# A change to a kernel

A Trainium2 kernel in raw Bass. Each change is traced through the code before it is run; then its result is given, and at the end why.

## The inputs

From the reference program:

~~~python
kernel_name = 'mk_adj_resnorm_d2_adj_512_050c91'
_drawn_inputs = setup_inputs
def setup_inputs(seed: int = 0):
    np.random.seed(seed)
    _w = jnp.asarray
    def _rec_inputs():
        import jax
        import jax.numpy as jnp
        _gk = jax.random.key(seed)
        x = -0.0002928 + 1 * jax.random.normal(jax.random.fold_in(_gk, 1), (3327, 512), jnp.float32)
        _a = jax.random.bernoulli(jax.random.fold_in(_gk, 2), 0.00961827, (3327, 3327))
        _af = _a.astype(jnp.float32)
        adj = _af
        return x, adj
    x, adj = _rec_inputs()
    def _L0_gnn_setup():
        import jax, jax.numpy as jnp
        import numpy as np
        N = 8192
        D = 512
        L = 2
        NEG_SLOPE = 0.01
        def _gat_layer(x, W, adj):
            proj = x @ W
            Wh, Ws = jnp.split(proj, 2, axis=-1)
            scores = Wh @ Ws.T
            a = jax.nn.softmax(scores, axis=-1) * adj
            out = a @ Wh
            out = out + x
            return jax.nn.leaky_relu(out, NEG_SLOPE)
        key = jax.random.key(seed)
        k1, k2, k3 = jax.random.split(key, 3)
        inputs = jax.random.normal(k1, (N, D), dtype=jnp.float32)
        adj = jax.random.randint(k2, (N, N), 0, 2).astype(jnp.float32)
        W_stack = jax.random.normal(k3, (L, D, 2 * D), dtype=jnp.float32) * (1.0 / np.sqrt(D))
        return {'inputs': inputs, 'adj': adj, 'W_stack': W_stack}
    _L0_gnn_all = _L0_gnn_setup()
    _L0_gnn_in = {k: v for k, v in _L0_gnn_all.items() if k in ('W_stack', )}
    del _L0_gnn_all
    def _L1_gnn_setup():
        import jax, jax.numpy as jnp
        import numpy as np
        def _bin_sign(v):
            return jnp.sign(v)
        def _bin_sign_z(v):
            return jnp.maximum(jnp.sign(v), 0.0)
        key = jax.random.key(seed)
        k1, k2, k3 = jax.random.split(key, 3)
        N, D_IN, D_OUT = (8192, 512, 512)
        x = jax.random.normal(k1, (N, D_IN), dtype=jnp.float32)
        support = jax.random.uniform(k2, (N, N), dtype=jnp.float32)
        weight = jax.random.normal(k3, (D_OUT, D_IN), dtype=jnp.float32)
        return {'x': x, 'support': support, 'weight': weight}
    _L1_gnn_all = _L1_gnn_setup()
    _L1_gnn_in = {k: v for k, v in _L1_gnn_all.items() if k in ('weight', )}
    del _L1_gnn_all
    return {
        "x": x,
        "adj": adj,
        "L0_gnn_W_stack": _L0_gnn_in["W_stack"],
        "L1_gnn_weight": _L1_gnn_in["weight"],
    }
def setup_inputs(seed=0):
    import zlib
    import numpy as np
    out = dict(_drawn_inputs(seed))
    spreads = {}
    factors = {}
    for name, (base, spread) in spreads.items():
        noise = np.random.default_rng([zlib.crc32(name.encode()), seed]).standard_normal(out[name].shape)
        drawn = base * np.exp(spread * noise) if base else spread * noise
        out[name] = jnp.asarray(drawn.astype(out[name].dtype))
    for name, factor in factors.items():
        out[name] = (out[name] * factor).astype(out[name].dtype)
    return out
~~~

## The kernel

This version passes the check below. Parts that the changes do not touch are left out, as marked.

~~~python
import math
from contextlib import ExitStack
import concourse.bass as bass
from concourse import mybir
from concourse.alu_op_type import AluOpType as ALU
ACT = mybir.ActivationFunctionType
F32 = mybir.dt.float32
F32R = mybir.dt.float32r
F16 = mybir.dt.float16
BF16 = mybir.dt.bfloat16
U16 = mybir.dt.uint16
U32 = mybir.dt.uint32
AX_X = mybir.AxisListType.X
REDUCE_MAX = bass.bass_isa.ReduceOp.max
P = 128
HI, LO = 0, 1
BANK = 512
SLOPE = 0.01
# ... lines 19 to 53 left out
class Chain:
# ... lines 55 to 59 left out
    def link(self, instruction):
        self.done += 1
        instruction.then_inc(self.sem, 1)
        self.engine.wait_ge(self.sem, self.base + self.done)
def build(nc, N, x, adj, adj_t, w_stack, weight, out):
    NP, D = x.shape
    T = NP // P
    DC = D // P
    J = T // 2
    LAYERS = w_stack.shape[0]
    assert T == 4 * WIDE + 2 and D == BANK
    with ExitStack() as whole:
# ... lines 72 to 75 left out
        kept = {
# ... lines 77 to 81 left out
            "adj_low": keep("adj_low", [P, 2 * J * STEPS], F32),
        }
        sems = {name: sem(name) for name in (
            "w_loaded", "w_peak", "w_peak_all", "w_scale_ready", "w_hi", "w_split", "squared", "norm_peak", "norm_all",
            "norm_filled", "roots_ready", "row_scale_ready", "evict_ready", "x_hi", "x_lo", "rows_made", "rows_copied",
# ... lines 87 to 96 stand in the diff
        x_mid = nc.dram_tensor("x_mid", [NP, D], F32, kind="Internal").ap()
        centred = nc.dram_tensor("centred", [NP, D], F32, kind="Internal").ap()
        adj_t16 = nc.dram_tensor("adj_t16", list(adj_t.shape), BF16, kind="Internal").ap()
        products_kept = nc.dram_tensor("products_kept", [NP, D], F16, kind="Internal").ap()
        s_rows = nc.dram_tensor("s_rows", [J * P, 4 * D], F16, kind="Internal").ap()
        layer_in = x
        with ExitStack() as s:
            values = s.enter_context(nc.sbuf_tensor("values", [P, T, 2, D], F16))
            keys_t = s.enter_context(nc.sbuf_tensor("keys_t", [P, 2, 7, 2, 2 * WIDE * P], F16))
            keys_last = s.enter_context(nc.sbuf_tensor("keys_last", [P, 2, DC, 2 * P], F16))
            for layer in range(LAYERS):
                last = layer == LAYERS - 1
                layer_out = centred if last else x_mid
                project(nc, sems, layer, layer_in, w_stack, kept, values, keys_t, keys_last, s_rows, T, DC, D)
                attend(nc, sems, layer, layer_in, x, adj, layer_out, kept, values, keys_t, keys_last, s_rows,
                       weight, products_kept, adj_t, adj_t16, N, NP, T, DC, D, last)
                layer_in = x_mid
        binary_layer(nc, sem, centred, products_kept, adj_t, adj_t16, out, kept, T, DC, D)
# ... lines 115 to 117 left out
def project(nc, sems, layer, x_in, w_stack, kept, values, keys_t, keys_last, s_rows, T, DC, D):
    scales, norms2, row_scale, evict = (kept[n] for n in ("scales", "norms2", "row_scale", "evict"))
    (w_loaded, w_peak, w_peak_all, w_scale_ready, w_hi, w_split, squared, norm_peak, norm_all, norm_filled, roots_ready,
     row_scale_ready, evict_ready) = (
        sems[n] for n in ("w_loaded", "w_peak", "w_peak_all", "w_scale_ready", "w_hi", "w_split", "squared",
                          "norm_peak", "norm_all", "norm_filled", "roots_ready", "row_scale_ready", "evict_ready"))
    x_loaded, x_turned = sems["x_loaded"], sems["x_turned"]
    x_hi, x_lo, rows_made, rows_copied, keys_summed, queries_summed = (
        sems[n] for n in ("x_hi", "x_lo", "rows_made", "rows_copied", "keys_summed", "queries_summed"))
    keys_hi, keys_lo, values_hi, values_lo, sums_hi, sums_lo = (
        sems[n] for n in ("keys_hi", "keys_lo", "values_hi", "values_lo", "sums_hi", "sums_lo"))
    keys_turned, sums_stored = sems["keys_turned"], sems["sums_stored"]
    own = sems["project_chain"][layer]
    W2 = w_stack.shape[2]
    H = D // 2
    J = T // 2
    RING, X_RING = 4, 3
    first_pair, first_tile = layer * J, layer * T
# ... lines 136 to 144 left out
    with ExitStack() as s:
        def sb(name, shape, dt):
            return s.enter_context(nc.sbuf_tensor(f"{name}_p{layer}", shape, dt))
# ... lines 148 to 154 left out
        squares = kb[:].rearrange("p e (s b) n -> p (e s) (b n)", b=2)
# ... lines 156 to 161 left out
        x_rows = values[:].bitcast(F32).rearrange("p t h d -> p t (h d)")
# ... lines 163 to 165 left out
        with nc.Block() as block:
            @block.sync
            def _(sp):
                def load_x(i):
                    if i >= RING:
                        sp.wait_ge(load_sem(i), landed_load(i) - 16)
                    sp.dma_start(x_rows[:, 2 * i:2 * i + 2], pairs_in[i]).then_inc(load_sem(i), 16)
# ... lines 173 to 179 left out
                def turn_keys(i):
                    if i < J - 1:
                        for half, done in ((HI, keys_hi), (LO, keys_lo)):
                            sp.wait_ge(done, first_pair + i + 1)
                            sp.dma_start_transpose(
                                keys_t[:, half, :, :, i * P:(i + 1) * P].rearrange("p b c n -> p (b c) n"),
                                key_rows[:, half]).then_inc(keys_turned[half], 16)
                    else:
                        for half, done in ((HI, keys_hi), (LO, keys_lo)):
                            sp.wait_ge(done, first_pair + i + 1)
                            for two in (0, 1):
                                sp.dma_start_transpose(
                                    keys_last[:, half, :, two * P:(two + 1) * P],
                                    key_rows[:, half, two * D:(two + 1) * D]).then_inc(keys_turned[half], 16)
                def store_sums(i):
                    sp.wait_ge(sums_hi, first_pair + i + 1)
                    sp.wait_ge(sums_lo, first_pair + i + 1)
                    sp.dma_start(s_rows[i * P:(i + 1) * P, :],
                                 sum_rows[:].rearrange("p h n -> p (h n)")).then_inc(sums_stored, 16)
                sp.dma_start(w_raw, w_stack[layer].rearrange("(c p) n -> p c n", p=P)).then_inc(w_loaded, 16)
# ... lines 200 to 213 stand in the diff
                    sp.wait_ge(keys_turned[half], 16 * (J + 1) * (layer + 1))
                sp.wait_ge(sums_stored, 16 * J * (layer + 1))
            @block.gpsimd
            def _(pool):
                def sum_keys(i):
                    b = kb[:, i % 2]
                    pool.wait_ge(rows_copied, 4 * (first_pair + i) + 3)
                    if i >= 2:
                        pool.wait_ge(keys_lo, first_pair + i - 1)
                    done = 4 * (first_pair + i) - 4 * layer
                    pool.tensor_tensor(b[:, T1], b[:, B12], b[:, B11], ALU.subtract).then_inc(keys_summed, 1)
                    pool.tensor_tensor(b[:, T3], b[:, B22], b[:, B12], ALU.subtract).then_inc(keys_summed, 1)
                    pool.wait_ge(keys_summed, done + 1)
                    pool.tensor_tensor(b[:, T2], b[:, B22], b[:, T1], ALU.subtract).then_inc(keys_summed, 1)
                    pool.wait_ge(keys_summed, done + 3)
                    pool.tensor_tensor(b[:, T4], b[:, B21], b[:, T2], ALU.subtract).then_inc(keys_summed, 1)
                def sum_queries(i):
                    pool.wait_ge(rows_copied, 4 * (first_pair + i) + 4)
                    if i >= 1:
                        pool.wait_ge(sums_lo, first_pair + i)
                    done = 4 * (first_pair + i)
                    pool.tensor_tensor(vb[:, S1], vb[:, A21], vb[:, A22], ALU.add).then_inc(queries_summed, 1)
                    pool.tensor_tensor(vb[:, S3], vb[:, A11], vb[:, A21], ALU.subtract).then_inc(queries_summed, 1)
                    pool.wait_ge(queries_summed, done + 1)
                    pool.tensor_tensor(vb[:, S2], vb[:, S1], vb[:, A11], ALU.subtract).then_inc(queries_summed, 1)
                    pool.wait_ge(queries_summed, done + 3)
                    pool.tensor_tensor(vb[:, S4], vb[:, A12], vb[:, S2], ALU.subtract).then_inc(queries_summed, 1)
# ... lines 241 to 249 left out
            def _(act):
# ... lines 251 to 259 left out
                def copy_rows(t, side):
                    i, two = t // 2, t % 2
                    act.wait_ge(rows_made, 2 * (first_tile + t) + side + 1)
                    bank = p_rows[:, i % 2, 2 * two + side].rearrange("p (b n) -> p b n", n=H)
                    if side == 0:
                        if i >= 2:
                            act.wait_ge(keys_lo, first_pair + i - 1)
                        into = kb[:, i % 2, B11:B22] if two == 0 else kb[:, i % 2, B12:B22 + 1:3]
                        if i == J - 1 and two == 1:
                            into = kb[:, i % 2, B22:T2]
                    else:
                        if i >= 1:
                            act.wait_ge(queries_summed, 4 * (first_pair + i))
# ... lines 273 to 283 stand in the diff
                    if i >= 1:
                        act.wait_ge(keys_turned[HI], 16 * (layer * (J + 1) + i))
# ... lines 286 to 291 stand in the diff
                    act.activation(sum_rows[:, HI], vb[:, S1:].rearrange("p b n -> p (b n)"),
                                   ACT.Copy).then_inc(sums_hi, 1)
                if layer == 0:
                    for t in range(T):
# ... lines 296 to 298 left out
                        act.activation(squares[:, t % 8], x_rows[:, t], ACT.Square,
# ... lines 300 to 310 left out
                for t in range(X_RING):
                    halve_x(t)
                act.wait_ge(squared, T)
# ... lines 314 to 324 stand in the diff
                def halve_x(t):
                    dve.wait_ge(x_hi, first_tile + t + 1)
# ... lines 327 to 342 stand in the diff
                chain.link(dve.memset(exponent[:], EXPONENT_BITS))
                dve.wait_ge(w_loaded, 16 * (layer + 1))
                dve.reduce_max(small[:, 0:1], w_raw.rearrange("p c n -> p (c n)"), AX_X,
                               apply_absolute_value=True).then_inc(w_peak, 1)
                dve.wait_ge(w_peak_all, layer + 1)
                chain.link(dve.tensor_scalar(small[:, 2:3], small[:, 1:2], LEAST_BOUND, None, ALU.max))
                chain.link(dve.reciprocal(small[:, 3:4], small[:, 2:3]))
                chain.link(dve.tensor_scalar(small[:, 4:5], small[:, 3:4], TOP, None, ALU.mult))
# ... lines 351 to 353 left out
                for c in range(DC):
                    dve.wait_ge(w_hi, DC * layer + c + 1)
                    dve.scalar_tensor_tensor(out=w16[:, LO, c], in0=w_raw[:, c],
                                             scalar=scales[:, W_SCALE:W_SCALE + 1], in1=w16[:, HI, c],
                                             op0=ALU.mult, op1=ALU.subtract).then_inc(w_split, 1)
# ... lines 359 to 376 left out
                chain.link(dve.reciprocal(small[:, 8:9], scales[:, W_SCALE:W_SCALE + 1]))
                chain.link(dve.tensor_tensor(small[:, 9:10], small[:, 8:9], scales[:, SCALE:SCALE + 1], ALU.mult))
                chain.link(dve.reciprocal(roots[:, 1, 0:T], row_scale[:]))
                dve.tensor_scalar(evict[:], roots[:, 1, 0:T], small[:, 9:10], None, ALU.mult).then_inc(evict_ready, 1)
                chain.link(dve.reciprocal(small[:, 10:11], scales[:, SCALE:SCALE + 1]))
                chain.link(dve.tensor_tensor(scales[:, KEY_SCALE_INV2:KEY_SCALE_INV2 + 1],
                                             small[:, 10:11], small[:, 10:11], ALU.mult))
                chain.link(dve.tensor_scalar(scales[:, NEG_INV2:NEG_INV2 + 1],
                                             scales[:, KEY_SCALE_INV2:KEY_SCALE_INV2 + 1], -1.0, None, ALU.mult))
                chain.link(dve.tensor_scalar(scales[:, OUT_SCALE:OUT_SCALE + 1], small[:, 10:11],
# ... lines 387 to 395 stand in the diff
                    i, two = t // 2, t % 2
                    if i >= 2:
                        pe.wait_ge(rows_copied, 4 * (first_pair + i - 1))
                    out = p_rows[:, i % 2, 2 * two + side]
                    cols = slice(D, 2 * D) if side == 0 else slice(0, D)
                    for c in range(DC):
                        if t == 0 and side == 0:
                            pe.wait_ge(w_split, DC * layer + c + 1)
                        for n, (xh, wh) in enumerate(((HI, HI), (HI, LO), (LO, HI))):
# ... lines 405 to 412 left out
STEPS = 7
WIDE = 6
def attend(nc, sems, layer, x_in, x_first, adj, rows_out, kept, values, keys_t, keys_last, s_rows,
           weight, products_out, adj_t, adj_t16, N, NP, T, DC, D, last_layer):
    scales, norms2, var_eps, adj_low = (kept[n] for n in ("scales", "norms2", "var_eps", "adj_low"))
    (products_made, scores_copied, scores_read, shift_ready, drop_ready, drop_done, exp_done, masked, probs_hi,
     probs_split, mixed, accumulated, x_used, rows_done, adj_checked, pad_zeroed) = (
        sems[n] for n in ("products_made", "scores_copied", "scores_read", "shift_ready", "drop_ready", "drop_done",
# ... lines 421 to 427 stand in the diff
        above, bits_turned, sign_products, products_kept, products_stored, adj_cast = (
            sems[n] for n in ("above", "bits_turned", "sign_products", "products_kept", "products_stored", "adj_cast"))
    J = T // 2
    H = D // 2
    COLS = 2 * 2 * P
    first_pair = layer * J
    first_window = first_pair * STEPS
    windows = J * STEPS
# ... lines 436 to 449 left out
    def products_before(w):
        return (first_pair + pair_of(w)) * (7 * WIDE + 2) + 7 * step_of(w)
    def copies_before(w):
        return (first_pair + pair_of(w)) * 3 * WIDE + 3 * step_of(w)
    def reads_before(w):
# ... lines 455 to 460 stand in the diff
        return unit(w, u) + 1
    def landed_probs(w):
# ... lines 463 to 465 left out
    uses = 4 if last_layer else 2
    def used(i, n):
        return layer * 2 * J + uses * i + n
    with ExitStack() as s:
        def sb(name, shape, dt):
            return s.enter_context(nc.sbuf_tensor(f"{name}_a{layer}", shape, dt))
# ... lines 472 to 476 left out
        probs_t = sb("probs_t", [P, 2, 2, 8, P], F16)
        q_t = sb("q_t", [P, 2, 32, P], F16)
# ... lines 479 to 485 stand in the diff
        factor = sb("factor", [P, 2, 2], F32)
        sums = sb("sums", [P, 2, 2], F32)
        total = sb("total", [P, 2], F32)
        r = sb("r", [P, 4], F32)
        stats = sb("stats", [P, 8], F32)
        waited = sb("waited", [P, 1], F32)
        if last_layer:
            signs_t = sb("signs_t", [P, DC, D], F16)
            bits = sb("bits", [P, D], F16)
            bits_t = sb("bits_t", [P, DC, P], F16)
            product_rows = sb("product_rows", [P, D], F16)
# ... lines 497 to 509 left out
        def queries(i, block, half, c):
            places = {A11: 4 * half, A12: 4 * half + 2, A21: 8 + 4 * half, A22: 8 + 4 * half + 2}
            at = places[block] if block in places else 16 + 8 * half + 2 * (block - S1)
            return q_t[:, (first_pair + i) % 2, at + c, :]
        with nc.Block() as block:
            @block.sync
            def _(sp):
                def turn_queries(i):
                    if i >= 2:
                        sp.wait_ge(products_made, products_before(STEPS * (i - 1)))
                    if last_layer and i == 1:
                        sp.wait_ge(signs_made, 1)
                    b = (first_pair + i) % 2
                    for n, (rows, into) in enumerate((
# ... lines 524 to 526 left out
                        sp.dma_start_transpose(into, rows).then_inc(q_ready[b][n], 16)
                def load_adj(w, u):
                    n = unit(w, u)
                    if (w, u) >= (1, 1):
                        sp.wait_ge(masked, n - ADJ_RING + 1)
                        if not last_layer:
                            sp.wait_ge(adj_checked, n - ADJ_RING + 1)
                    t = 2 * pair_of(w) + u
                    at = step_of(w) * COLS
                    sp.dma_start(adj_rows[:, n % ADJ_RING, 0:width(w)],
                                 adj[t * P:(t + 1) * P, at:at + width(w)]).then_inc(adj_loaded[n % ADJ_RING], 16)
# ... lines 538 to 543 left out
                def load_x(i):
                    if i >= 1:
                        sp.wait_ge(x_used, used(i, 0))
# ... lines 547 to 560 stand in the diff
                        sp.wait_ge(sign_products, t)
                    sp.dma_start_transpose(bits_t[:], bits[:]).then_inc(bits_turned, 16)
                def store_products(t):
                    sp.wait_ge(products_kept, t + 1)
                    sp.dma_start(products_out[t * P:(t + 1) * P, :], product_rows[:]).then_inc(products_stored, 16)
                turn_queries(0)
                load_adj(0, 0)
                load_adj(0, 1)
                load_adj(1, 0)
# ... lines 570 to 576 stand in the diff
                        if w < windows:
                            load_adj(w, 1)
                        turn_probs(w - 1, 1)
                        if w + 1 < windows:
                            load_adj(w + 1, 0)
                    if last_layer and w == 1:
                        for q in range(DC):
                            sp.wait_ge(signs_made, 1)
                            sp.dma_start_transpose(signs_t[:, :, q * P:(q + 1) * P],
                                                   sign_rows[:, q * D:(q + 1) * D]).then_inc(signs_turned, 16)
                    if step == 2 and i + 1 < J:
# ... lines 588 to 612 stand in the diff
            def _(pe):
                def strassen(w, name, q_block, k_block, first):
                    cols = slice(step_of(w) * 2 * P, (step_of(w) + 1) * 2 * P)
                    for c in range(2):
                        for n, (qh, kh) in enumerate(passes):
# ... lines 618 to 647 left out
                def sign_product(t, w):
                    if t == 0:
                        pe.wait_ge(signs_turned, 16 * DC)
                    pe.wait_ge(bits_turned, 16 * (t + 1))
                    if 0 <= w - 3 < windows:
                        pe.wait_ge(accumulated, through(w - 3, 1))
                    if t >= 1:
                        pe.wait_ge(products_kept, t)
                    for c in range(DC):
# ... lines 657 to 668 stand in the diff
                        if step == 0:
                            pe.wait_ge(q_ready[b][0], landed_q)
                        free(w, 3)
# ... lines 672 to 678 left out
                    if w < windows and wide(w):
                        if step == 0:
# ... lines 681 to 686 left out
                    if w < windows and wide(w):
                        pe.wait_ge(scores_copied, copies_before(w) + 2)
                        strassen(w, SET_A, S3, T3 - 1, False)
# ... lines 690 to 697 stand in the diff
                        if step == 0:
                            pe.wait_ge(q_ready[b][2], landed_q)
                        pe.wait_ge(scores_copied, copies_before(w) + 3)
# ... lines 701 to 704 left out
            def _(act):
                def copy_scores(w, n):
                    if not (w < windows and wide(w)):
# ... lines 708 to 732 left out
                                   ACT.Copy, scale=PROB_SCALE).then_inc(probs_hi, 1)
                def keep_product(t):
                    act.wait_ge(sign_products, t + 1)
# ... lines 736 to 746 stand in the diff
                    if 0 <= w - 1 < windows:
                        halve(w - 1, 0)
                        halve(w - 1, 1)
                    copy_scores(w, 2)
            @block.gpsimd
            def _(pool):
                casts = 0
                for w in range(windows):
                    if step_of(w) == WIDE and valid(w) < width(w):
                        pool.wait_ge(pad_zeroed, first_pair + pair_of(w) + 1)
                    for u in (0, 1):
                        n = unit(w, u)
                        pool.wait_ge(adj_loaded[n % ADJ_RING], 16 * (n // ADJ_RING + 1))
# ... lines 760 to 771 left out
            def _(dve):
                chain = Chain(dve, own)
# ... lines 774 to 785 left out
                def read_rest(w):
# ... lines 787 to 792 left out
                    else:
# ... lines 794 to 798 left out
                        if valid(w) < width(w):
                            dve.memset(row[:, slot(w), :, valid(w):width(w)], 0.0).then_inc(pad_zeroed, 1)
                def make_shift(w):
                    b, step = slot(w), step_of(w)
# ... lines 803 to 807 left out
                    if step > 0:
                        dve.wait_ge(shift_ready, first_window + w + 1)
                        dve.tensor_tensor(drop[:, b], shift[:, b], shift[:, 1 - b], ALU.subtract).then_inc(drop_ready, 1)
                def split(w, u):
# ... lines 812 to 814 left out
                    dve.scalar_tensor_tensor(out=half[:, width(w):2 * width(w)], in0=row[:, slot(w), u, 0:width(w)],
                                             scalar=PROB_SCALE, in1=half[:, 0:width(w)],
                                             op0=ALU.mult, op1=ALU.subtract).then_inc(probs_split, 1)
# ... lines 818 to 825 left out
                def accumulate(w, u):
# ... lines 827 to 829 left out
                    else:
                        dve.wait_ge(accumulated, through(w - 1, u))
                        dve.scalar_tensor_tensor(out=acc[:, u], in0=acc[:, u], scalar=factor[:, slot(w), u:u + 1],
                                                 in1=p_out[:, u], op0=ALU.mult, op1=ALU.add).then_inc(accumulated, 1)
                def add_rows(i):
                    dve.wait_ge(accumulated, through(STEPS * i + WIDE, 1))
                    chain.link(dve.reciprocal(r[:, 0:2], total[:]))
                    chain.link(dve.tensor_scalar(r[:, 2:4], r[:, 0:2], scales[:, OUT_SCALE:OUT_SCALE + 1], None, ALU.mult))
# ... lines 838 to 875 stand in the diff
                    words = adj_rows[:, n % ADJ_RING, 0:width(w)].bitcast(U16).rearrange("p (c two) -> p two c", two=2)
                    dve.reduce_max(adj_low[:, n:n + 1], words[:, 0], AX_X).then_inc(adj_checked, 1)
                def make_signs():
                    dve.wait_ge(weight_loaded, 16)
                    dve.tensor_scalar(negative, weight_rows, 0.0, None, ALU.is_lt).then_inc(negative_made, 1)
# ... lines 881 to 887 stand in the diff
                        make_shift(w - 1)
                    if w < windows and wide(w):
                        read_first(w)
                    if not last_layer and 0 <= w - 1 < windows:
                        check_adj(w - 1, 0)
# ... lines 893 to 903 stand in the diff
                        add_total(w - 2)
                        accumulate(w - 2, 0)
                    if 0 <= w - 1 < windows:
                        split(w - 1, 1)
                    if w < windows and wide(w):
                        read_second(w)
                    if 0 <= w - 2 < windows:
                        accumulate(w - 2, 1)
def binary_layer(nc, sem, centred, products_in, adj_t, adj_t16, out, kept, T, DC, D):
# ... lines 913 to 916 left out
    (roots, rstd_made, low_bits_found, low_bits_max,
     low_bits_ready, adj_hi_made, adj_lo_made, sums_done, var_made, std_made,
     rows_done, own, products_wide) = (sem(f"{n}_b") for n in names)
# ... lines 920 to 922 left out
    adj_loaded, y_loaded, stored = (
        [sem(f"{n}{b}_b") for b in (0, 1)] for n in ("adj_loaded", "y_loaded", "stored"))
    adj16_loaded = [sem(f"adj16_loaded{r}_b") for r in range(4)]
    LINKS = 5
    with ExitStack() as s:
        def sb(name, shape, dt):
            return s.enter_context(nc.sbuf_tensor(f"{name}_b", shape, dt))
# ... lines 930 to 942 left out
        work = sb("work", [P, 2, D], F32)
        y_rows = sb("y_rows", [P, 2, D], F32)
        stats = sb("stats", [P, 2, 8], F32)
# ... lines 946 to 955 left out
        with nc.Block() as block:
            @block.sync
            def _(sp):
                def load_adj16(t, r):
                    sp.dma_start(adj16[:, r], adj_t16[bass.ds(t * P, P), :]).then_inc(adj16_loaded[r], 16)
                def tiles_of(split):
                    if split:
                        for t, b in row_tiles(sp, T):
                            if from_tile(t, 1):
                                sp.wait_ge(adj_lo_made, t)
                            sp.dma_start(adj_raw[:, 0], adj_t[bass.ds(t * P, P), :]).then_inc(adj_loaded[0], 16)
# ... lines 967 to 981 left out
            def _(pe):
                def tiles_of(split):
                    if split:
                        for t, b in row_tiles(pe, T):
                            pe.wait_ge(adj_lo_made, t + 1)
                            pe.wait_ge(products_wide, 1)
                            if from_tile(t, 2):
                                pe.wait_ge(rows_done, t - 1)
# ... lines 990 to 995 left out
                    else:
                        for t, r in quad_tiles(pe, T):
                            pe.wait_ge(adj16_loaded[r], landed(t, r, ring=4))
                            if from_tile(t, 2):
                                pe.wait_ge(rows_done, t - 1)
# ... lines 1001 to 1008 left out
            def _(act):
# ... lines 1010 to 1012 left out
                def copy_hi(t):
                    act.wait_ge(adj_loaded[0], 16 * (t + 1))
# ... lines 1015 to 1019 left out
                def tiles_of(split):
                    for t, b in row_tiles(act, T):
# ... lines 1022 to 1025 left out
                        act.wait_ge(rows_done, t + 1)
                        act.dma_start(out[bass.ds(t * P, P), :], y_rows[:, b]).then_inc(stored[b], 16)
# ... lines 1028 to 1030 left out
                for b in (0, 1):
                    act.wait_ge(stored[b], 16 * (T // 2))
            @block.vector
            def _(dve):
# ... lines 1035 to 1040 left out
                def make_lo(t):
                    dve.wait_ge(adj_hi_made, t + 1)
                    dve.tensor_tensor(adj_lo[:, 0], adj_raw[:, 0], adj_hi[:, 0].bitcast(F32),
                                      ALU.subtract).then_inc(adj_lo_made, 1)
                def tiles_of(split):
                    chain = Chain(dve, own, LINKS)
# ... lines 1047 to 1050 left out
                    for t, b in row_tiles(dve, T):
                        if split:
                            make_lo(t)
                        chain.tile(t)
# ... lines 1055 to 1062 left out
                        dve.tensor_scalar(std[:, b, 0:1], stats[:, b, 7:8], EPS, None, ALU.add).then_inc(var_made, 1)
                        dve.wait_ge(std_made, t + 1)
                        chain.link(dve.reciprocal(std[:, b, 2:3], std[:, b, 1:2]))
                        if from_tile(t, 2):
                            dve.wait_ge(stored[b], landed(t - 2, b))
                        dve.tensor_scalar(y_rows[:, b], work[:, b], stats[:, b, 6:7], std[:, b, 2:3],
                                          ALU.subtract, ALU.mult).then_inc(rows_done, 1)
                        assert chain.done == LINKS
                by_low_bits(dve, tiles_of)
def kernel(x, adj, L0_gnn_W_stack, L1_gnn_weight):
# ... lines 1073 to 1079 left out
    x_rows = np.zeros((padded, d), x.dtype)
# ... lines 1081 to 1098 left out
~~~

## The check

Each version is built for the chip and then run in the instruction-level simulator with its race detector on. The run must end, and the outputs must be finite and agree with the reference within bounds. A version can fail by a data race, a semaphore race, a deadlock, NaN or inf, wrong values, a read of memory that it has not written, or a refusal by the build. The simulator fills memory that was never written with NaN and refuses most reads of bytes that still belong to an earlier tile.

## Change 1, to the kernel above

~~~diff
--- before.py
+++ after.py
@@ -87,10 +87,10 @@
             "keys_summed", "queries_summed", "keys_hi", "keys_lo", "values_hi", "values_lo", "sums_hi", "sums_lo",
             "sums_stored", "products_made", "scores_copied", "scores_read", "shift_ready", "drop_ready", "drop_done",
             "exp_done", "masked", "probs_hi", "probs_split", "mixed", "accumulated", "x_used", "rows_done",
-            "adj_checked", "pad_zeroed", "stored", "weight_loaded", "negative_made", "signs_made", "signs_turned",
+            "adj_checked", "pad_zeroed", "weight_loaded", "negative_made", "signs_made", "signs_turned",
             "above", "bits_turned", "sign_products", "products_kept", "products_stored", "adj_cast")}
         sems.update({name: [sem(f"{name}{r}") for r in range(count)] for name, count in (
-            ("x_loaded", 4), ("x_turned", 4), ("keys_turned", 2), ("adj_loaded", 3), ("row_loaded", 2),
+            ("x_loaded", 4), ("x_turned", 4), ("keys_turned", 2), ("adj_loaded", 3), ("row_loaded", 2), ("first_loaded", 2), ("stored", 2),
             ("project_chain", LAYERS), ("attend_chain", LAYERS))})
         sems["q_ready"] = [[sem(f"q_ready{b}{n}") for n in range(3)] for b in (0, 1)]
         sems["probs_ready"] = [[sem(f"probs_ready{b}{u}") for u in (0, 1)] for b in (0, 1)]
@@ -200,14 +200,15 @@
                 for i in range(J if layer == 0 else RING):
                     load_x(i)
                 for i in range(J):
+                    if i >= 3:
+                        turn_keys(i - 3)
                     turn_x(2 * i)
+                    if i >= 3:
+                        store_sums(i - 3)
                     turn_x(2 * i + 1)
                     if layer > 0 and i + RING < J:
                         load_x(i + RING)
-                    if i >= 2:
-                        turn_keys(i - 2)
-                        store_sums(i - 2)
-                for i in (J - 2, J - 1):
+                for i in range(J - 3, J):
                     turn_keys(i)
                     store_sums(i)
                 for half in (HI, LO):
@@ -273,11 +274,13 @@
                             act.wait_ge(values_lo, first_pair + i)
                         into = vb[:, 2 * two:2 * two + 2]
                     act.activation(into, bank, ACT.Copy, scale=evict[:, t:t + 1]).then_inc(rows_copied, 1)
-                def halve_rows(i):
+                def halve_values(i):
                     act.wait_ge(x_lo, first_tile + 2 * i + 2)
                     act.wait_ge(rows_copied, 4 * (first_pair + i + 1))
                     act.activation(values[:, 2 * i:2 * i + 2, HI], vb[:, A11:S1].rearrange("p (t b) n -> p t (b n)", t=2),
                                    ACT.Copy).then_inc(values_hi, 1)
+                def halve_keys(i):
+                    act.wait_ge(rows_copied, 4 * (first_pair + i) + 3)
                     used = 4 if i == J - 1 else 7
                     if i < J - 1:
                         act.wait_ge(keys_summed, 4 * (first_pair + i + 1 - layer))
@@ -286,6 +289,7 @@
                         act.wait_ge(keys_lo, first_pair + i)
                     act.activation(key_rows[:, HI, 0:used * H], kb[:, i % 2, B11:B11 + used].rearrange("p b n -> p (b n)"),
                                    ACT.Copy).then_inc(keys_hi, 1)
+                def halve_sums(i):
                     act.wait_ge(queries_summed, 4 * (first_pair + i + 1))
                     if i >= 1:
                         act.wait_ge(sums_stored, 16 * (first_pair + i))
@@ -314,11 +318,15 @@
                 act.wait_ge(evict_ready, layer + 1)
                 for i in range(J):
                     for two in (0, 1):
-                        for side in (0, 1):
-                            copy_rows(2 * i + two, side)
+                        copy_rows(2 * i + two, 0)
+                        if i >= 1:
+                            (halve_keys, halve_sums)[two](i - 1)
+                        copy_rows(2 * i + two, 1)
                         if 2 * i + X_RING + two < T:
                             halve_x(2 * i + X_RING + two)
-                    halve_rows(i)
+                    halve_values(i)
+                halve_keys(J - 1)
+                halve_sums(J - 1)
             @block.vector
             def _(dve):
                 chain = Chain(dve, own)
@@ -327,16 +335,18 @@
                     dve.scalar_tensor_tensor(out=x16[:, t % X_RING, LO], in0=x_rows[:, t],
                                              scalar=row_scale[:, t:t + 1], in1=x16[:, t % X_RING, HI],
                                              op0=ALU.mult, op1=ALU.subtract).then_inc(x_lo, 1)
-                def halve_rows(i):
+                def halve_values(i):
                     dve.wait_ge(values_hi, first_pair + i + 1)
                     dve.tensor_tensor(values[:, 2 * i:2 * i + 2, LO], vb[:, A11:S1].rearrange("p (t b) n -> p t (b n)", t=2),
                                       values[:, 2 * i:2 * i + 2, HI], ALU.subtract).then_inc(values_lo, 1)
+                def halve_keys(i):
                     used = 4 if i == J - 1 else 7
                     dve.wait_ge(keys_hi, first_pair + i + 1)
                     if i >= 1:
                         dve.wait_ge(keys_turned[LO], 16 * (layer * (J + 1) + i))
                     dve.tensor_tensor(key_rows[:, LO, 0:used * H], kb[:, i % 2, B11:B11 + used].rearrange("p b n -> p (b n)"),
                                       key_rows[:, HI, 0:used * H], ALU.subtract).then_inc(keys_lo, 1)
+                def halve_sums(i):
                     dve.wait_ge(sums_hi, first_pair + i + 1)
                     dve.tensor_tensor(sum_rows[:, LO], vb[:, S1:].rearrange("p b n -> p (b n)"),
                                       sum_rows[:, HI], ALU.subtract).then_inc(sums_lo, 1)
@@ -387,9 +397,13 @@
                                              1.0 / PROB_SCALE, None, ALU.mult))
                 for i in range(J):
                     for two in (0, 1):
+                        if i >= 1:
+                            (halve_keys, halve_sums)[two](i - 1)
                         if 2 * i + X_RING + two < T:
                             halve_x(2 * i + X_RING + two)
-                    halve_rows(i)
+                    halve_values(i)
+                halve_keys(J - 1)
+                halve_sums(J - 1)
             @block.tensor
             def _(pe):
                 def make_rows(t, side):
@@ -421,7 +435,8 @@
                           "exp_done", "masked", "probs_hi", "probs_split", "mixed", "accumulated", "x_used",
                           "rows_done", "adj_checked", "pad_zeroed"))
     q_ready, adj_loaded, probs_ready = sems["q_ready"], sems["adj_loaded"], sems["probs_ready"]
-    row_loaded, stored, own = sems["row_loaded"], sems["stored"], sems["attend_chain"][layer]
+    row_loaded, first_loaded, stored, own = (
+        sems["row_loaded"], sems["first_loaded"], sems["stored"], sems["attend_chain"][layer])
     if last_layer:
         weight_loaded, negative_made, signs_made, signs_turned = (
             sems[n] for n in ("weight_loaded", "negative_made", "signs_made", "signs_turned"))
@@ -455,6 +470,11 @@
         return (first_pair + pair_of(w)) * (4 * WIDE + 2) + 4 * step_of(w)
     def drops_to(w):
         return (first_pair + pair_of(w)) * (STEPS - 1) + step_of(w)
+    def late_tiles(w, *after):
+        for u, steps in enumerate(after):
+            i = (w - steps) // STEPS - 1
+            if 0 <= i < J and (w - steps) % STEPS == 0:
+                yield 2 * i + u, u
     def unit(w, u):
         return 2 * (first_window + w) + u
     def through(w, u):
@@ -479,7 +499,8 @@
         acc = sb("acc", [P, 2, D], F32)
         x_rows = sb("x_rows", [P, 2, D], F32)
         work = sb("work", [P, 2, D], F32)
-        y_rows = sb("y_rows", [P, D], F32)
+        squares = sb("squares", [P, D], F32)
+        first_rows = squares
         peaks = sb("peaks", [P, 2, 2, 3], F32)
         shift = sb("shift", [P, 2, 2], F32)
         drop = sb("drop", [P, 2, 2], F32)
@@ -547,14 +568,17 @@
                     for u in (0, 1):
                         t = 2 * i + u
                         sp.dma_start(x_rows[:, u], x_in[t * P:(t + 1) * P, :]).then_inc(row_loaded[u], 16)
-                def load_first(i):
-                    for u in (0, 1):
-                        t = 2 * i + u
-                        sp.wait_ge(x_used, used(i, u + 1))
-                        sp.dma_start(x_rows[:, u], x_first[t * P:(t + 1) * P, :]).then_inc(row_loaded[u], 16)
+                def load_first(i, u):
+                    t = 2 * i + u
+                    into = first_rows[:] if u == 0 else x_rows[:, 0]
+                    if u == 1:
+                        sp.wait_ge(x_used, used(i, 1))
+                    elif i >= 1:
+                        sp.wait_ge(x_used, used(i - 1, 3))
+                    sp.dma_start(into, x_first[t * P:(t + 1) * P, :]).then_inc(first_loaded[u], 16)
                 def store(t):
                     sp.wait_ge(rows_done, layer * T + t + 1)
-                    sp.dma_start(rows_out[t * P:(t + 1) * P, :], y_rows[:]).then_inc(stored, 16)
+                    sp.dma_start(rows_out[t * P:(t + 1) * P, :], work[:, t % 2]).then_inc(stored[t % 2], 16)
                 def turn_bits(t):
                     sp.wait_ge(above, t + 1)
                     if t >= 1:
@@ -570,7 +594,7 @@
                 if last_layer:
                     sp.dma_start(weight_rows.rearrange("p (r n) -> p r n", n=D),
                                  weight.rearrange("(r p) n -> p r n", p=P)).then_inc(weight_loaded, 16)
-                for w in range(windows + 6):
+                for w in range(windows + STEPS + 2):
                     i, step = pair_of(w), step_of(w)
                     if 0 <= w - 1 < windows:
                         turn_probs(w - 1, 0)
@@ -588,25 +612,21 @@
                         turn_queries(i + 1)
                     if step == 5 and i < J:
                         load_x(i)
-                    if i >= 1:
-                        if last_layer:
-                            if step == 2:
-                                load_first(i - 1)
-                            if step == 3:
-                                store(2 * i - 2)
-                                turn_bits(2 * i - 2)
-                            if step == 4:
-                                store(2 * i - 1)
-                                turn_bits(2 * i - 1)
-                                store_products(2 * i - 2)
-                            if step == 5:
-                                store_products(2 * i - 1)
-                        else:
-                            if step == 2:
-                                store(2 * i - 2)
-                            if step == 3:
-                                store(2 * i - 1)
-                sp.wait_ge(stored, 16 * T * (layer + 1))
+                    if last_layer:
+                        if step == 6 and i < J:
+                            load_first(i, 0)
+                        if i >= 1 and step == 2:
+                            load_first(i - 1, 1)
+                        for t, at in late_tiles(w, 3, 5):
+                            store(t)
+                            turn_bits(t)
+                        for t, at in late_tiles(w, 5, 7):
+                            store_products(t)
+                    else:
+                        for t, at in late_tiles(w, 2, 3):
+                            store(t)
+                for b in (0, 1):
+                    sp.wait_ge(stored[b], 16 * J * (layer + 1))
                 if last_layer:
                     sp.wait_ge(products_stored, 16 * T)
             @block.tensor
@@ -657,12 +677,13 @@
                         last = pe.matmul(p_out[:, 1], bits_t[:, c, :], signs_t[:, c],
                                          start=(c == 0), stop=(c == DC - 1))
                     last.then_inc(sign_products, 1)
-                for w in range(windows + 6):
+                for w in range(windows + STEPS + 2):
                     i, step = pair_of(w), step_of(w)
                     b = (first_pair + i) % 2
                     landed_q = 16 * ((first_pair + i) // 2 + 1)
-                    if last_layer and i >= 1 and step in (4, 5):
-                        sign_product(2 * (i - 1) + step - 4, w)
+                    made_now = list(late_tiles(w, 5, 7)) if last_layer else []
+                    for t, at in made_now:
+                        sign_product(t, w)
                     if w >= windows:
                         pass
                     elif wide(w):
@@ -690,8 +711,8 @@
                     elif w < windows:
                         free(w, 4)
                         plain(w, SET_B, 1)
-                    if last_layer and i >= 1 and step in (4, 5):
-                        pe.wait_ge(products_kept, 2 * (i - 1) + step - 4 + 1)
+                    for t, at in made_now:
+                        pe.wait_ge(products_kept, t + 1)
                     mix(w - 2, 1, 0)
                     mix(w - 2, 1, 1)
                     if w < windows and wide(w):
@@ -736,11 +757,11 @@
                     if t >= 1:
                         act.wait_ge(products_stored, 16 * t)
                     act.activation(product_rows[:], p_out[:, 1], ACT.Copy).then_inc(products_kept, 1)
-                for w in range(windows + 6):
+                for w in range(windows + STEPS + 2):
                     i, step = pair_of(w), step_of(w)
                     copy_scores(w, 0)
-                    if last_layer and i >= 1 and step in (4, 5):
-                        keep_product(2 * (i - 1) + step - 4)
+                    for t, at in late_tiles(w, 5, 7) if last_layer else ():
+                        keep_product(t)
                     if 0 <= w - 1 < windows:
                         exps(w - 1)
                     copy_scores(w, 1)
@@ -838,38 +859,37 @@
                     if last_layer and i == 0:
                         dve.wait_ge(signs_turned, 16 * DC)
                     for u in (0, 1):
-                        loads = (layer * J + 2 * i + 1) if last_layer else (i + 1)
-                        dve.wait_ge(row_loaded[u], 16 * loads)
+                        dve.wait_ge(row_loaded[u], 16 * (first_pair + i + 1))
+                        if i >= 1:
+                            dve.wait_ge(stored[u], 16 * (first_pair + i))
                         dve.scalar_tensor_tensor(out=work[:, u], in0=acc[:, u], scalar=r[:, 2 + u:3 + u],
                                                  in1=x_rows[:, u], op0=ALU.mult, op1=ALU.add).then_inc(x_used, 1)
                 def make_y(i, u):
                     t = 2 * i + u
                     g = layer * T + t
+                    y = work[:, u]
                     dve.wait_ge(x_used, used(i, u + 1))
-                    if t >= 1:
-                        dve.wait_ge(stored, 16 * g)
                     if not last_layer:
-                        dve.scalar_tensor_tensor(out=y_rows[:], in0=work[:, u], scalar=SLOPE, in1=work[:, u],
+                        dve.scalar_tensor_tensor(out=y, in0=y, scalar=SLOPE, in1=y,
                                                  op0=ALU.mult, op1=ALU.max).then_inc(rows_done, 1)
                         dve.wait_ge(rows_done, g + 1)
-                        chain.link(dve.tensor_tensor_reduce(work[:, u], y_rows[:], y_rows[:], 1.0, 0.0,
+                        chain.link(dve.tensor_tensor_reduce(squares[:], y, y, 1.0, 0.0,
                                                             ALU.mult, ALU.add, norms2[:, t:t + 1]))
                     else:
-                        chain.link(dve.scalar_tensor_tensor(out=y_rows[:], in0=work[:, u], scalar=SLOPE, in1=work[:, u],
+                        chain.link(dve.scalar_tensor_tensor(out=y, in0=y, scalar=SLOPE, in1=y,
                                                             op0=ALU.mult, op1=ALU.max))
-                        dve.wait_ge(row_loaded[u], 16 * (layer * J + 2 * i + 2))
-                        dve.tensor_tensor(work[:, u], y_rows[:], x_rows[:, u], ALU.add).then_inc(x_used, 1)
+                        dve.wait_ge(first_loaded[u], 16 * (i + 1))
+                        dve.tensor_tensor(y, y, first_rows[:] if u == 0 else x_rows[:, 0], ALU.add).then_inc(x_used, 1)
                         dve.wait_ge(x_used, used(i, u + 3))
-                        chain.link(dve.bn_stats(stats[:, 0:6], work[:, u]))
+                        chain.link(dve.bn_stats(stats[:, 0:6], y))
                         dve.memset(waited[:], 0.0)
                         chain.link(dve.bn_aggr(stats[:, 6:8], stats[:, 0:6]))
                         chain.link(dve.tensor_scalar(var_eps[:, t:t + 1], stats[:, 7:8], EPS, None, ALU.add))
-                        dve.tensor_scalar(y_rows[:], work[:, u], stats[:, 6:7], None,
-                                          ALU.subtract).then_inc(rows_done, 1)
+                        dve.tensor_scalar(y, y, stats[:, 6:7], None, ALU.subtract).then_inc(rows_done, 1)
+                        dve.wait_ge(rows_done, g + 1)
                         if t >= 1:
                             dve.wait_ge(bits_turned, 16 * t)
-                        dve.tensor_scalar(bits[:], work[:, u], stats[:, 6:7], 0.0,
-                                          ALU.subtract, ALU.is_gt).then_inc(above, 1)
+                        dve.tensor_scalar(bits[:], y, 0.0, None, ALU.is_gt).then_inc(above, 1)
                 def check_adj(w, u):
                     n = unit(w, u)
                     dve.wait_ge(adj_loaded[n % ADJ_RING], 16 * (n // ADJ_RING + 1))
@@ -881,7 +901,7 @@
                     dve.wait_ge(negative_made, 1)
                     dve.scalar_tensor_tensor(out=sign_rows, in0=weight_rows, scalar=0.0, in1=negative,
                                              op0=ALU.is_gt, op1=ALU.subtract).then_inc(signs_made, 1)
-                for w in range(windows + 6):
+                for w in range(windows + STEPS + 2):
                     i, step = pair_of(w), step_of(w)
                     if 0 <= w - 1 < windows:
                         read_rest(w - 1)
@@ -893,11 +913,10 @@
                         check_adj(w - 1, 1)
                     if last_layer and w == 1:
                         make_signs()
-                    if i >= 1:
-                        if step == 2:
-                            add_rows(i - 1)
-                        if step in ((3, 4) if last_layer else (2, 3)):
-                            make_y(i - 1, step - (3 if last_layer else 2))
+                    if i >= 1 and step == 2 and i <= J:
+                        add_rows(i - 1)
+                    for t, u in late_tiles(w, 3, 5) if last_layer else late_tiles(w, 2, 3):
+                        make_y(t // 2, u)
                     if 0 <= w - 1 < windows:
                         split(w - 1, 0)
                     if 0 <= w - 2 < windows:
~~~

### Trace

1. Hunks in order.
 - Semaphores: `stored` becomes a list of two, and `first_loaded` (two) is new.
 - `project` on SP: `turn_keys` and `store_sums` move from lag 2 to lag 3 and interleave with `turn_x`.
 - `project` on ACT and DVE: `halve_rows` is split into `halve_values(i)`, `halve_keys(i-1)` and `halve_sums(i-1)`, using `kb`, `vb`, `key_rows`, `sum_rows`.
 - `attend` names: unpacking of the two lists, and `late_tiles`.
 - Buffers: `y_rows` becomes `squares` of the same 2 KiB, with `first_rows = squares`.
 - SP: `load_first(i, u)`, `store` from `work[:, t % 2]`, the new late schedule, and final waits on both `stored`.
 - PE, ACT and DVE: loops run to `windows + STEPS + 2`, with tiles placed by `late_tiles`.
 - DVE: `add_rows` waits `stored[u]`; `make_y` works in place in `work[:, u]`.

2. Constants. N=3327, D=512, T=26, J=13, STEPS=7, windows=91. The loops run w=0..99. `late_tiles(w, 3, 5)` yields tile 2i at w=7i+10 and tile 2i+1 at w=7i+12. For i=12 these are 94 and 96. `(5, 7)` gives 7i+12 and 7i+14, so 96 and 98 at the end. `(2, 3)` gives 93 and 94. All are below 100 and each tile appears once. `add_rows` at step 2 with `i <= J` ends at w=93 (i=13); w=100 is not reached.

3. `project`: can ACT's `halve_keys(j)` in iteration j+1 wait on something SP can never issue? It waits `keys_turned[HI]` for `turn_keys(j-1)`, which opens SP iteration j+2. Before that SP needs `turn_x` up to tile 2j+3. ACT iterations 0..j halved tiles up to 2j+4 (initial 0..2, then 2k+3 and 2k+4), and DVE the same by the end of its iteration j. Keys of pair j-1 come from ACT and DVE iteration j. SP iteration j+1 also holds `turn_keys(j-2)` and `store_sums(j-2)`, produced in iteration j-1. No cycle.

4. `halve_sums(j)` on ACT waits `sums_stored` 16*(first_pair+j), meaning `store_sums(j-1)` in SP iteration j+2, after `turn_x(2j+4)`. That tile was halved in iteration j. Its destination slot is in an omitted line, but PE can finish every tile up to 2j+3: their transposes precede, and its printed wait `rows_copied, 4 * (first_pair + i - 1)` for pair j+1 names pair j-1. Sums of pair j-1 come from iteration j. It closes.

5. `halve_x(2i+3)` and `halve_x(2i+4)` reuse the three-slot `x16`, so need `turn_x(2i)` and `turn_x(2i+1)`. These lie in SP iteration i behind `turn_keys(i-3)` and `store_sums(i-3)`, made in iteration i-2. The lag of 3 fits.

6. Overwrites. `copy_rows(2i, 0)` writes `kb[i % 2]` after `keys_lo >= first_pair+i-1`, so pair i-2 is split. `copy_rows(2i, 1)` writes `vb` after `values_lo` and `queries_summed` of pair i-1. The sums region is still unread then, but `sum_queries(i)` waits `sums_lo, first_pair + i`. `halve_keys(i)` waits `rows_copied` 4*(first_pair+i)+3, the third of the unchanged four copies, which covers the last pair without Pool sums; for earlier pairs `keys_summed` adds the rest. DVE's `halve_values(i-1)` precedes its `halve_keys(i-1)`, so ACT's wait on `values_lo` is met.

7. Tail of `project`. ACT iteration 12 waits for `turn_keys(10)` and `store_sums(10)`; SP reaches them after `turn_x(25)`, tile 25 being halved at iteration 11 (2*11+3). Then `halve_keys(12)` waits for `turn_keys(11)`, second in the final loop. The count J+1 per layer is unchanged. It drains.

8. `attend`, `work`. `store(t)` reads `work[:, u]` after `rows_done >= layer*T+t+1`. The next writer is `add_rows(i)`, which waits `stored[u] >= 16*(first_pair+i)`, all earlier pairs of both layers. For i=0 of layer 1, SP ended layer 0 on `stored[b] >= 16*13`. Only one store per semaphore is in flight, so partial increments cannot mix (the Trainium skill's DMA page asks for one semaphore per in-flight slot).

9. `x_rows` and `first_rows` in the last layer. `used(i, n)` = 26+4i+n. `add_rows` gives counts 1 and 2, `make_y(i,0)` gives 3 and `make_y(i,1)` gives 4. `load_first(i,1)` overwrites `x_rows[:, 0]` after count 1, the add that read that half. `load_first(i,0)` writes `squares` after count 3 of pair i-1, its last reader. `load_x(i)` waits `used(i, 0)`, all four counts of pair i-1, so includes `make_y(i-1,1)`. No last-layer instruction uses `squares` otherwise: the reduction is under `not last_layer`.

10. Counts: `row_loaded[u]` now gets J loads per layer and `add_rows` waits 16*(first_pair+i+1). For layer 1, i=0 this is 224 = 16*14. `first_loaded[u]` is used in the last layer alone and waits 16*(i+1). They agree.

11. Does SP's wait for DVE make a loop? SP window w opens with `turn_probs(w-1, 0)`, which depends on `split(w-1, 0)` after `make_y` on DVE, so anything `make_y` needs must be issued by SP in window w-1 or before. `make_y(i-1,0)` at 7i+3 needs `load_first(i-1,0)` from 7i-1 and `turn_bits(2i-3)` from 7i-2. `make_y(i-1,1)` at 7i+5 needs `load_first(i-1,1)` from 7i+2 and `turn_bits(2i-2)` from 7i+3. `add_rows(i-1)` at 7i+2 needs accumulation of window 7i-1, done at DVE window 7i+1. All are earlier.

12. Sign products. PE takes tile 2i-2 at 7i+5 (bits turned at 7i+3) and tile 2i-1 at 7i+7 (turned at 7i+5). SP's `turn_bits(2i-1)` at 7i+5 waits for PE's product at the start of 7i+5, already possible. ACT's `keep_product` needs the previous product row stored: 7i for the first, 7i+5 for the second. Between product and `products_kept` PE issues scores for w, which ACT's `copy_scores(w, 0)` needs; ACT then reaches `keep_product`. The omitted bodies of `free` and the first copy are unchanged in this order, now at step 0 instead of step 4.

13. PSUM `p_out[:, 1]`: the product waits `accumulated, through(w - 3, 1)`, the previous mix's reader; at w=96 that guard is skipped, but `bits_turned` follows `above`, which follows `add_rows(12)` and its `accumulated` wait. The next mix waits `products_kept`. No bank conflict appears.

14. In-place arithmetic. The leaky step reads and writes identical addresses; chain links, `x_used` or `rows_done` waits separate each DVE write from its next read. The Trainium skill's Vector page says the DRAIN does not protect such a read, and here semaphores do. After mean subtraction and `rows_done >= g+1`, `bits = y > 0` equals the old two-operation test. Before the next `bits` write `bits_turned` is waited.

15. Space and names: 2 KiB replaces 2 KiB, three semaphores are added, and `late_tiles` uses `J` defined above it. Aliases for `weight_rows`, `negative` and `sign_rows` are omitted; `add_rows` still waits `signs_turned` before `work`.

16. Weighing: nothing printed gives a cycle, a race or a changed value. The riskiest access is `load_first(i, 1)` into `x_rows[:, 0]`, closed by `sp.wait_ge(x_used, used(i, 1))` before and `load_x`'s `used(i, 0)` after. Forecast: the version passes, the remaining doubt lying in omitted lines.

Verdict before the run: it passes the check (chance of passing: 87 in 100).

### Result

The version passed the check. It also gave the right result on a Trainium2 chip.

## Why change 1 passed

A near version deadlocked:

~~~text
DeadlockException: Deadlock detected!
simulate(): machine quiescent with 5 timeline(s) still parked — deadlock:
  Core 0: ACT waits for SP, SP waits for DVE, DVE waits for ACT.
  The program has branches, so an instruction said to be still to come may never run.
  Core 0: ACT is stuck at I-588 (EventSemaphore, just before kernel.py:289): keys_turned0 (Sem160) is 0 and must be >= 16. SP I-96 (DmaTransposeAnt, kernel.py:184) would add 16, but comes 2 instructions after I-93, where SP is stuck; 27 more instructions would add to it.
[cut]
~~~

From that version to this one:

~~~diff
--- before.py
+++ after.py
@@ -201,11 +201,12 @@
                     load_x(i)
                 for i in range(J):
+                    if i >= 3:
+                        turn_keys(i - 3)
                     turn_x(2 * i)
+                    if i >= 3:
+                        store_sums(i - 3)
                     turn_x(2 * i + 1)
                     if layer > 0 and i + RING < J:
                         load_x(i + RING)
-                    if i >= 3:
-                        turn_keys(i - 3)
-                        store_sums(i - 3)
                 for i in range(J - 3, J):
                     turn_keys(i)
~~~

The easiest place to break is SP's order between transposing pair rows and turning x tiles. In ACT iteration 2, `halve_keys(1)` waits for `keys_turned[HI]` to reach 16, which only `turn_keys(0)` supplies, and it stands before `halve_x(7)`. By then tiles 0 to 6 are halved: 0 to 2 first, then 3 and 4, then 5 and 6.

In the near version SP iteration 3 placed `turn_x(6)` and `turn_x(7)` before `turn_keys(0)`. Tile 7 was not halved, so SP waited for DVE, DVE for ACT's high half, and ACT for SP. The message gives that ring: ACT stuck with `keys_turned0` at 0 of 16, the adding `DmaTransposeAnt` I-96 coming after I-93, where SP is stuck. That I-93 belongs to `turn_x(7)` is likely; the message does not name the tile.

Here `turn_keys(i - 3)` opens the iteration, so it needs only tiles up to 5 turned. `store_sums(0)` follows `turn_x(6)`; tile 6 is halved in iteration 1, before `halve_sums(1)` waits for it. The rule comes from the code and the message: a wait must not stand ahead of work that its own signaller needs first.

The trace in hindsight. The forecast was right. Step 3 decided it: `turn_keys(j-1)` "opens SP iteration j+2" and needs tiles only to 2j+3, with 2j+4 already halved; step 4 does the same for the sums. Step 12 is false in "now at step 0 instead of step 4": tile 2i-2 moves from step 4 to 5, tile 2i-1 from step 5 to 0. Its order argument stands. Step 16 named `load_first(i, 1)` as riskiest, while the near version broke in the order that step 3 tested. Steps 4, 12 and 15 leaned on omitted lines: the turn slot, `free`, and the aliases. The simulator pass settles these for the simulated run, and the chip gave the right result.

To carry over. When a software pipeline's lag or interleaving changes on an engine that issues waits and DMAs in program order, list for each transfer which later engine step waits on it, and check that everything queued ahead of it was produced before that wait.
